# A change to a kernel

A Trainium2 kernel in raw Bass. Each change is traced through the code before it is run; then its result is given, and at the end why.

## The inputs

From the reference program:

~~~python
kernel_name = 'mk_audio_tower_d1_tok_audfeat256_r4_9af0e5'
~~~

The reference program's inputs, by name, type and shape:

~~~text
x: float32 [128, 125, 64]
L0_tok_w: float32 [5, 1, 64]
L0_tok_b: float32 [64]
L0_tok_gamma: float32 [64]
L0_tok_beta: float32 [64]
L0_tok_alpha: float32 [64]
L0_attn_A_log: float32 [16]
L0_attn_D_param: float32 [64]
L0_attn_scale: float32 [64]
L0_attn_W_dt: float32 [64, 64]
L0_attn_b_dt: float32 [64]
L0_attn_W_B: float32 [16, 64]
L0_attn_b_B: float32 [16]
L0_attn_W_C: float32 [16, 64]
L0_attn_b_C: float32 [16]
L0_ffn_Wr: float32 [64, 64]
L0_ffn_br: float32 [64]
L0_ffn_W1: float32 [64, 64, 128]
L0_ffn_b1: float32 [64, 128]
L0_ffn_W2: float32 [64, 128, 64]
L0_ffn_b2: float32 [64, 64]
~~~

## The kernel

This version passes the check below. Parts that the changes do not touch are left out, as marked.

~~~python
from contextlib import ExitStack
import concourse.bass as bass
from concourse import mybir
F32 = mybir.dt.float32
I32 = mybir.dt.int32
U32 = mybir.dt.uint32
ALU = mybir.AluOpType
ACT = mybir.ActivationFunctionType
ET = mybir.EngineType
AX_X = mybir.AxisListType.X
P = 128
T_IN = 125
C = 64
TAPS = 5
L = 63
GL = 7
NG = L // GL
CHUNKS = 3
GPC = NG // CHUNKS
CL = GL * GPC
SL = 16
NSL = -(-L // SL)
PL = 8
NPL = -(-L // PL)
PUT = 3
PN = 2
N = 16
S = L + 1
DC = 16
NDC = C // DC
U = DC * S
BANK = 512
E = 64
HID = 128
TOK = P * L
ROW = 68
TILES = L + E - 1
PAIRS = TILES // 2
# ... lines 39 to 45 stand in the diff
DT_RESTART = 1e18
NPROJ = C + 2 * N
H_CR, HCP_CR, ADD_CR, G_CR, H2_CR = 4, 2, 2, 1, 1
RING = 4
WRING = 7
YRING = 4
WROW = HID + C + 1
OUT = 3 * C
CQ = -(-L // 8)
IDS = 32
def slab(n):
# ... lines 57 to 62 stand in the diff
    return k + 1 - dve_upto(k)
class Chain:
    def __init__(self, eng, sem, at=0):
        self.eng, self.sem, self.at = eng, sem, at
    def link(self, ins):
        ins.then_inc(self.sem, 1)
        self.at = self.at + 1
        self.eng.wait_ge(self.sem, self.at)
def build(nc, x, w, b, gamma, beta, alpha, A_log, D_param, scale, W_dt, b_dt, W_B, b_B, W_C, b_C,
          Wr, br, W1, b1, W2, b2, out):
# ... lines 73 to 75 left out
    with ExitStack() as ctx:
        def sb(name, shape, dt=F32):
            return ctx.enter_context(nc.sbuf_tensor(name, shape, dt))
        def sem(name):
            return ctx.enter_context(nc.semaphore(name))
        XPAIRS = L + 2
        x_w1 = sb("x_w1", [P, XPAIRS * P])
        hg = sb("hg", [P, L, C])
        xp1 = sb("xp1", [P, L, ROW])
        dt_t = sb("dt_t", [P, C * S])
        xt = sb("xt", [P, XPAIRS * P])
        us_lg = sb("us_lg", [P, C * S])
        bc = sb("bc", [P, 2 * N, S])
        w_ring = sb("w_ring", [P, 4, U])
        hh_ring = sb("hh_ring", [P, 5, U])
        ident = sb("ident", [P, P])
        ident2 = sb("ident2", [P, C])
        ones = sb("ones", [P, P])
        tri = sb("tri", [P, P])
        wconv = sb("wconv", [P, 3, C])
        wcol = sb("wcol", [P, 3])
# ... lines 97 to 103 stand in the diff
        eps = sb("eps", [P, 3])
        stats = sb("stats", [P, NG, 6])
        gn = sb("gn", [P, 5])
        pad_rows = sb("pad_rows", [P, 2 * UNIT * C])
        mx = sb("mx", [P, L, 8])
        mi = sb("mi", [P, L, 8], U32)
# ... lines 110 to 116 stand in the diff
        lsm = sb("lsm", [P, 7, L])
        gate2 = sb("gate2", [P, L])
        row_i = sb("row_i", [P, 4, L], I32)
        slot_i = sb("slot_i", [P, 2, L], I32)
        tile_no_i = sb("tile_no_i", [P, 1], I32)
        tile_no = sb("tile_no", [P, 1])
# ... lines 123 to 125 left out
        uT = xt[0:C + 1, 0:3 * GL * P].rearrange("p (k n) -> p k n", k=3)
        dt = dt_t[:, :]
        up = xt[:, C * S:2 * C * S]
        us3 = us_lg[:, :].rearrange("p (d s) -> p d s", s=S)
        logits = us_lg[:, 0:L * E].rearrange("p (l e) -> p l e", e=E)
        hh_flat = hh_ring[:, :, :].rearrange("p k n -> p (k n)")
        gtmp = hh_flat[:, 0:2 * SL * C].rearrange("p (k l d) -> p k l d", k=2, d=C)
        h_gamma = xt[:, 0:L * C].rearrange("p (l d) -> p l d", d=C)
# ... lines 134 to 146 stand in the diff
        w_in = x_w1[:, 0:o].rearrange("p (k t n) -> p k t n", k=WRING, n=WROW)
        rows_in = x_w1[:, o:o + RING * UNIT * P].rearrange("p (k q n) -> p k q n", k=RING, n=P)
        o += RING * UNIT * P
        xT_e = x_w1[:, o:o + 2 * P].rearrange("p (k n) -> p k n", k=2)
        o += 2 * P
        hT_e = x_w1[:, o:o + 4 * P].rearrange("p (k t n) -> p k t n", k=2, n=P)
        o += 4 * P
        y_e = x_w1[:, o:o + YRING * 2 * C].rearrange("p (k t d) -> p k t d", k=YRING, d=C)
        y1 = xt[:, 0:L * C].rearrange("p (l d) -> p l d", d=C)
        y2 = xt[:, L * C:2 * L * C].rearrange("p (l d) -> p l d", d=C)
        ps = ctx.enter_context(nc.psum_tensor("ps", [P, 8, BANK], F32))
        def banks(a, n):
            return ps[:, a:a + n, :].rearrange("p k n -> p (k n)")
        s_x = [sem(f"s_x{g}") for g in range(NG)]
# ... lines 161 to 165 left out
        s_moew = sem("s_moew")
        s_pack = sem("s_pack")
        s_padw = sem("s_padw")
        s_zero = sem("s_zero")
# ... lines 170 to 179 left out
        s_dve = sem("s_dve")
# ... lines 181 to 194 left out
        s_uTc = sem("s_uTc")
# ... lines 196 to 210 left out
        s_h = sem("s_h")
        s_hcv = sem("s_hcv")
        s_hcp = sem("s_hcp")
        s_skip = sem("s_skip")
        s_add = sem("s_add")
# ... lines 216 to 221 stand in the diff
        s_stat = sem("s_stat")
        s_std = sem("s_std")
        s_nmr = sem("s_nmr")
        s_ln2 = sem("s_ln2")
        s_cnt = sem("s_cnt")
        s_tot = sem("s_tot")
# ... lines 228 to 231 left out
        s_slot = sem("s_slot")
        s_disp = [sem(f"s_disp{k}") for k in range(2)]
# ... lines 234 to 243 left out
        s_yl = [[sem(f"s_yl{k}_{g}") for g in range(NG)] for k in range(2)]
# ... lines 245 to 256 left out
        def settle(eng):
            eng.sem_inc(s_settled, 1)
# ... lines 259 to 264 left out
        def _(sp):
            flat = x.rearrange("b t c -> b (t c)")
            cut = [0] + [min((2 * GL * (g + 1) + 2), T_IN) for g in range(NG - 1)] + [T_IN]
            sp.dma_start(wcol[0:C, 0:1], w[4, 0, :].rearrange("(c a) -> c a", a=1)).then_inc(s_wcol, 16)
            for g in range(NG):
                a, z = cut[g] * C, cut[g + 1] * C
                sp.dma_start(x_w1[:, P + a:P + z], flat[:, a:z]).then_inc(s_x[g], 16)
            for v in range(2):
                half = slice(v * C, (v + 1) * C)
                sp.dma_start(wst[0:C, half], W_dt).then_inc(s_wproj, 16)
                sp.dma_start(wst[C:C + N, half], W_B).then_inc(s_wproj, 16)
                sp.dma_start(wst[C + N:NPROJ, half], W_C).then_inc(s_wproj, 16)
            for g in range(NG):
                sp.wait_ge(s_x[g], 16)
                sp.sem_inc(s_xready, 1)
            sp.wait_ge(s_pool, 5)
            for k in range(2):
                sp.dma_start(sorted_rows[k].rearrange("(p j t) r -> p j (t r)", p=P, t=2 * UNIT),
                             pad_rows[:, :].unsqueeze(1).broadcast_to([P, UNITS, 2 * UNIT * C])
                             ).then_inc(s_padw, 16)
            for k in range(2):
# ... lines 286 to 293 stand in the diff
            sp.dma_start(packed[:, :, HID + C:WROW], b1.unsqueeze(2), allow_slow_non_contiguous=True).then_inc(s_pack, 16)
            sp.wait_ge(s_zero, 7)
            for t in range(2):
                sp.dma_start(b2w[t * C:(t + 1) * C, t * C:(t + 1) * C], b2).then_inc(s_b2, 16)
            def load_weights(h, q, es):
                n = h * PAIRS + q
                if n >= WRING:
                    sp.wait_ge(s_yb, n - WRING + 1)
                for t in range(2):
                    sp.dma_start(w_in[:, n % WRING, t, :], packed[bass.ds(es[t], 1), :, :].rearrange("a p n -> (a p) n")
                                 ).then_inc(s_win[n % WRING], 16)
            def load_rows(h, u):
                n = h * UNITS + u
                if n >= RING:
                    g, v = (n - RING) // UNITS, (n - RING) % UNITS
                    sp.wait_ge(s_rT, g * PAIRS + min(UNIT * (v + 1), PAIRS))
# ... lines 310 to 312 left out
            sp.wait_ge(s_pack, 16 * 4)
            sp.wait_ge(s_xT, NG)
            u = 0
            for n in range(2 * PAIRS):
                h, q = n // PAIRS, n % PAIRS
                ahead = min(n - WRING + 2 + 2 * UNIT, 2 * PAIRS - 1)
                while n >= WRING and u <= unit_of(ahead) and (u < UNITS or n >= PAIRS):
                    if u % UNITS == 0:
                        sp.wait_ge(s_disp[u // UNITS], 16 * L)
                    load_rows(u // UNITS, u % UNITS)
                    u = u + 1
                if q == 0:
                    sp.wait_ge(s_tei, h + 1)
# ... lines 326 to 329 left out
            for g in range(NG):
                sp.wait_ge(s_fin, g + 1)
                sp.dma_start(out[:, g * GL:(g + 1) * GL, :], hg[:, g * GL:(g + 1) * GL, :]
                             ).then_inc(s_out, 16)
            sp.wait_ge(s_out, 16 * NG)
        @block.gpsimd
        def _(pool):
# ... lines 337 to 353 left out
            for g in range(NG):
                span = slice(GL * g, GL * (g + 1))
# ... lines 356 to 363 left out
            def normalise(g):
                m = slice(eight(g).stop - PN, eight(g).stop)
                scale, shift = (lsm[:, i, m].unsqueeze(2).broadcast_to([P, PN, C]) for i in (5, 6))
                pool.wait_ge(s_nm, PL * g // SL + 1)
                ch.link(pool.tensor_tensor(xn[:, m, :], hg[:, m, :], scale, ALU.mult))
                pool.tensor_tensor(xn[:, m, :], xn[:, m, :], shift, ALU.add).then_inc(s_lnq, 1)
            def scaled(n):
                m = slab(n)
                pool.wait_ge(s_ln, min(2 * n + 2, NPL))
                pool.wait_ge(s_lnq, min(2 * n + 2, NPL))
# ... lines 374 to 387 left out
            def make_w(c, k):
                if k == 0:
                    pool.wait_ge(s_up, c + 1)
                pool.wait_ge(s_h, c * N + k + 1)
                settle(pool)
                pool.tensor_tensor(w_ring[:, k % 4, :].rearrange("p (d s) -> p d s", s=S),
                                   up3[:, bass.ds(c * DC, DC), :],
                                   bc[:, k:k + 1, :].broadcast_to([P, DC, S]), ALU.mult).then_inc(s_w, 1)
            def chunk(c, last):
                for k in range(N):
# ... lines 398 to 401 left out
                    if not (last and k == N - 1):
                        pool.wait_ge(s_h, c * N + k + 1 + H_CR)
                        pool.wait_ge(s_add, c * (N + 1) + k + ADD_CR)
                        pool.tensor_tensor(hc_buf(k), h_buf(k),
                                           bc[:, N + k:N + k + 1, :].broadcast_to([P, DC, S]),
                                           ALU.mult).then_inc(s_hcp, 1)
            pool.wait_ge(s_bdiv, 1)
            make_w(0, 0)
            pool.wait_ge(s_up, 2)
            make_w(0, 1)
            pool.wait_ge(s_up, NDC)
# ... lines 413 to 429 stand in the diff
                for l in range(L):
                    pool.indirect_dma_start(
                        out=y[:, l, :], out_offset=None, in_=expert_out[k],
                        in_offset=bass.IndirectOffsetOnAxis(ap=slot_i[:, k, l:l + 1], axis=0)
                    ).then_inc(s_yl[k][l // GL], 16)
        @block.tensor
        def _(pe):
            def x_transposes(g, k):
                pe.wait_ge(s_xready, g + 1)
                t = banks(2 * k, 2)
                for j in range(GL):
                    last = pe.transpose(t[:, j * P:(j + 1) * P],
                                        x_w1[:, (GL * g + 1 + j) * P:(GL * g + 2 + j) * P], ident[:, :])
                last.then_inc(s_xT, 1)
            def conv(g, k):
                o = ps[:, 6 + [0, 1, 0][k], :]
                for j in range(GL + 2):
                    lo, hi = max(j - 2, 0), min(j, GL - 1)
                    m = lo - (j - 2)
                    last = pe.matmul(o[:, lo * C:(hi + 1) * C], xt[:, (GL * g + j) * P:(GL * g + j + 1) * P],
                                     wconv[:, m:m + hi - lo + 1, :],
                                     start=(j == 0), stop=(j == GL + 1), skip_group_check=True)
                last.then_inc(s_conv, 1)
            pe.wait_ge(s_ident, 1)
            pe.wait_ge(s_zero, 4)
# ... lines 455 to 457 left out
            for g in range(NG):
# ... lines 459 to 463 left out
                pe.wait_ge(s_xTc, min(g + 2, NG))
# ... lines 465 to 468 left out
            pe.transpose(ps[:, 0, 0:NPROJ], wst[:, :], ident[0:NPROJ, 0:NPROJ]).then_inc(s_wT, 1)
            pe.wait_ge(s_wcat, 2)
            pe.wait_ge(s_zero, 6)
            pe.wait_ge(s_y, NG)
            def project(g):
                pe.wait_ge(s_uTc, g + 1)
                if g >= 2:
                    pe.wait_ge(s_projc, g - 1)
                for j in range(PL // 2):
                    a = NPROJ * 2 * (j % 2)
                    last = pe.matmul(ps[:, 4 + 2 * (g % 2) + j // 2, a:a + 2 * NPROJ], uP[:, g % PUT, j * P:(j + 1) * P],
                                     wcat[:, :], start=True, stop=True)
                last.then_inc(s_proj, 1)
            for g in range(NPL):
                pe.wait_ge(s_ln, g + 1)
                pe.wait_ge(s_lnq, g + 1)
                if g >= 2:
                    pe.wait_ge(s_uTc, g - 1)
                for j in range(PL // 2):
                    a = (PL * g + 2 * j) * C
                    last = pe.transpose(ps[:, g % 2, j * P:(j + 1) * P], xn_flat[:, a:a + P], ident[:, :])
                last.then_inc(s_uT, 1)
# ... lines 491 to 493 left out
            pe.wait_ge(s_up, NDC)
            def ssm_sums(c, last):
                pe.wait_ge(s_h2, c + H2_CR)
                half = DC // 2
                for k in range(-1, N):
                    if k < 0:
                        pe.wait_ge(s_skip, DC * (c + 1))
                    elif last and k == N - 1:
                        pe.wait_ge(s_hcv, 1)
                    else:
                        pe.wait_ge(s_hcp, c * N + k + 1 + HCP_CR)
                    buf = 4 if k < 0 else 2 + k % 2
                    for i in range(2):
                        ins = pe.matmul(ps[:, i, :], ident[:, :], hh_ring[:, buf, i * BANK:(i + 1) * BANK],
                                        start=(k < 0), stop=(k == N - 1), skip_group_check=True)
                    ins.then_inc(s_add, 1)
                    if k < 0:
                        for i in range(2):
                            pe.matmul(ps[:, i, :].rearrange("p (d s) -> p d s", s=S)[:, :, 1:S], ident[:, :],
                                      hg[:, :, bass.ds(c * DC + i * half, half)].rearrange("p l d -> p d l"),
                                      start=False, stop=False, skip_group_check=True)
# ... lines 515 to 547 stand in the diff
            def rows_T(n):
                u = unit_of(n)
                if n % PAIRS % UNIT == 0:
                    pe.wait_ge(s_rows[u % RING], 16 * (u // RING + 1))
                pe.transpose(ps[:, n % 2, 0:P], rows_in[:, u % RING, n % PAIRS % UNIT, :], ident[:, :]).then_inc(s_rT, 1)
            def hidden(n):
                pe.wait_ge(s_win[n % WRING], 32 * (n // WRING + 1))
                pe.wait_ge(s_rTc, n + 1)
                for t in range(2):
                    last = pe.matmul(ps[:, 2 + 2 * (n % 2) + t, 0:P], w_in[t * C:(t + 1) * C, n % WRING, t, 0:HID],
                                     xT_e[t * C:(t + 1) * C, n % 2, :], start=True, stop=True)
                last.then_inc(s_hid, 1)
            def outputs(n):
# ... lines 561 to 564 left out
                for t in range(2):
                    last = pe.matmul(ps[:, 6 + n % 2, t * OUT:(t + 1) * OUT], hT_e[:, n % 2, t, :],
                                     w_in[:, n % WRING, t, 0:OUT], start=True, stop=True)
                last.then_inc(s_yps, 1)
# ... lines 569 to 579 left out
            def bias_of(q):
# ... lines 581 to 583 left out
                for j in range(4):
                    last = pe.matmul(ps[:, 4 + q % 2, j * P:(j + 1) * P], cT[:, q % 2, j * P:(j + 1) * P], b2w[:, :],
                                     start=True, stop=True)
                last.then_inc(s_cb, 1)
            for q in range(CQ):
# ... lines 589 to 591 left out
                for j in range(4):
                    last = pe.transpose(ps[:, q % 2, j * P:(j + 1) * P],
                                        comb[0][:, 8 * q + 2 * j:8 * q + 2 * j + 2, :].rearrange("p l e -> p (l e)"), ident[:, :])
                last.then_inc(s_cT, 1)
# ... lines 596 to 599 left out
        def _(act):
# ... lines 601 to 630 left out
            def normalise(g):
                act.wait_ge(s_nm, PL * g // SL + 1)
                for l in range(PL * g, eight(g).stop - PN):
                    last = act.activation(xn[:, l, :], hg[:, l, :], ACT.Identity, scale=lsm[:, 5, l:l + 1],
# ... lines 635 to 664 left out
            for h in range(2):
# ... lines 666 to 669 left out
                for c in (2 * h, 2 * h + 1):
                    act.activation(r0[c], parts[c][0], ACT.Exp, scale=-1.0).then_inc(s_r0, 1)
            act.wait_ge(s_acols, 4)
            def sum_out(c):
                act.wait_ge(s_add, (c + 1) * (N + 1) + ADD_CR)
                settle(act)
                act.activation(hg[:, :, bass.ds(c * DC, DC)].rearrange("p l d -> p d l"),
                               banks(0, 2).rearrange("p (d s) -> p d s", s=S)[:, :, 1:S], ACT.Copy
                               ).then_inc(s_h2, 1)
# ... lines 679 to 685 left out
            def exps(c, behind):
                for k in range(N):
                    d = dt[:, bass.ds(c * U, U)]
                    act.wait_ge(s_g, c * N + k + G_CR)
# ... lines 690 to 692 left out
                    act.activation(banks(6, 2), d, ACT.Tanh, scale=a_exp[:, 2, k:k + 1]).then_inc(s_th, 1)
                    act.wait_ge(s_h, c * N + k - 1 + H_CR)
# ... lines 695 to 697 left out
                    act.activation(banks(2 + 2 * (k % 2), 2), d, ACT.Exp, scale=a_exp[:, 1, k:k + 1]
                                   ).then_inc(s_dA, 1)
                    if k == 2 and behind:
                        sum_out(c - 1)
                    if k == 4 and c + 1 < NDC:
                        act.wait_ge(s_add, c * (N + 1) + 1 + ADD_CR)
                    if 4 <= k < 4 + DC // 2 and c + 1 < NDC:
                        skip(c + 1, 2 * (k - 4))
# ... lines 706 to 746 stand in the diff
                act.wait_ge(s_rT, n + 1)
                act.activation(xT_e[:, n % 2, :], ps[:, n % 2, 0:P], ACT.Copy).then_inc(s_rTc, 1)
            def relu_A(n):
                act.wait_ge(s_hid, n + 1)
                if n >= 2:
                    act.wait_ge(s_yps, n - 1)
                act.activation(hT_e[:, n % 2, 0, :], ps[:, 2 + 2 * (n % 2), 0:P], ACT.Relu,
# ... lines 754 to 771 left out
            for q in range(CQ):
# ... lines 773 to 775 left out
                act.activation(cT[:, q % 2, :], ps[:, q % 2, :], ACT.Copy).then_inc(s_cTc, 1)
        @block.vector
        def _(dve):
            ch = Chain(dve, s_dve)
            dve.memset(x_w1[:, 0:P], 0.0).then_inc(s_zero, 1)
            dve.memset(xt[:, 0:P], 0.0).then_inc(s_zero, 1)
# ... lines 782 to 788 stand in the diff
                dve.sem_inc(s, n)
            dve.memset(wcol[C:P, 0:1], 0.0).then_inc(s_dve, 1)
            dve.memset(eps[:, 0:1], EPS_GN).then_inc(s_dve, 1)
            dve.memset(eps[:, 1:2], EPS_LN).then_inc(s_dve, 1)
            dve.memset(eps[:, 2:3], 1.0).then_inc(s_dve, 1)
            dve.memset(dt.rearrange("p (d s) -> p d s", s=S)[:, :, 0:1], DT_RESTART).then_inc(s_dve, 1)
            dve.memset(bc[:, :, 0:1], 0.0).then_inc(s_dve, 1)
            ch.at = 6
            ch.link(dve.memset(xn[:, L, :], 0.0))
# ... lines 798 to 804 left out
            with dve.Fori(0, CHUNKS) as c:
                for k in range(GPC):
# ... lines 807 to 809 left out
                    dve.tensor_tensor(y, ps[:, 6 + [0, 1, 0][k], 0:GL * C].rearrange("p (l d) -> p l d", d=C),
                                      vecs[:, 0:1, :].broadcast_to([P, GL, C]), ALU.add).then_inc(s_y, 1)
                    dve.wait_ge(s_y, g + 1)
                    dve.bn_stats(stats[:, bass.ds(g, 1), :].rearrange("p a s -> p (a s)"),
                                 y.rearrange("p l d -> p (l d)")).then_inc(s_dve, 1)
            ch.at = 8 + NG
            dve.wait_ge(s_dve, ch.at)
# ... lines 817 to 821 left out
            dve.tensor_scalar(ps[:, 2, C:2 * C], vecs[:, 3, :], -1.0, None, ALU.add).then_inc(s_dve, 1)
# ... lines 823 to 826 left out
            dve.wait_ge(s_hgamma, NG)
            def group_norm(n):
# ... lines 829 to 834 left out
                dve.scalar_tensor_tensor(out=t, in0=h, scalar=0.0, in1=alpha_1.broadcast_to([P, w, C]),
                                         op0=ALU.min, op1=ALU.mult).then_inc(s_neg, 1)
# ... lines 837 to 851 left out
            def factors(n):
# ... lines 853 to 855 left out
                dve.scalar_tensor_tensor(out=lsm[:, 6, m], in0=mean2[:, m], scalar=-0.5, in1=lsm[:, 5, m],
                                         op0=ALU.mult, op1=ALU.mult).then_inc(s_nm, 1)
            def projected(g):
# ... lines 859 to 861 left out
                for i, (k0, k1, w) in enumerate(cuts):
                    a = 1 + PL * g + 4 * k0
                    span = slice(a, a + (k1 - k0) * w)
                    bias = b_proj[:, :].unsqueeze(2).unsqueeze(3).broadcast_to([P, NPROJ, k1 - k0, w])
                    dve.tensor_tensor(dt3[:, :, span].rearrange("p n (k m) -> p n k m", m=w), t[:, 0:C, k0:k1, 0:w],
                                      bias[:, 0:C], ALU.add).then_inc(s_dve, 1)
                    ch.at = ch.at + 1
                    last = dve.tensor_tensor(bc[:, :, span].rearrange("p n (k m) -> p n k m", m=w), t[:, C:NPROJ, k0:k1, 0:w],
                                             bias[:, C:NPROJ], ALU.add)
                    if i + 1 < len(cuts):
                        last.then_inc(s_dve, 1)
                        ch.at = ch.at + 1
                last.then_inc(s_projc, 1)
            def magnitudes(n):
                m = slab(n)
                dve.wait_ge(s_dve, ch.at)
# ... lines 878 to 894 left out
            dve.wait_ge(s_projc, NPL)
            dve.wait_ge(s_acols, 1)
            dve.tensor_scalar(a_exp[:, 1, :], a_exp[:, 0, :], -1.0, None, ALU.mult).then_inc(s_acols, 1)
            dve.tensor_scalar(a_exp[:, 2, :], a_exp[:, 0, :], -0.5, None, ALU.mult).then_inc(s_acols, 1)
            dve.reciprocal(a_exp[:, 3, :], a_exp[:, 0, :]).then_inc(s_acols, 1)
            dve.wait_ge(s_acols, 4)
# ... lines 901 to 907 stand in the diff
                ch.link(dve.scalar_tensor_tensor(out=d, in0=d, scalar=0.0, in1=t, op0=ALU.max, op1=ALU.add))
                dve.tensor_scalar(d, d, DT_MIN, None, ALU.max).then_inc(s_dt, 1)
            dve.wait_ge(s_dt, NDC)
            for c, (t, d, v, u) in enumerate(parts):
                r = banks(6 - 2 * c, 2)
                dve.wait_ge(s_r0, c + 1)
                ch.link(dve.tensor_tensor(t, d, r, ALU.mult))
                ch.link(dve.scalar_tensor_tensor(out=r, in0=t, scalar=-2.0, in1=r, op0=ALU.add, op1=ALU.mult))
                dve.tensor_tensor(v, r, u, ALU.mult).then_inc(s_up, 1)
            def times_tanh(i, k):
# ... lines 918 to 920 left out
                dve.tensor_tensor(wv, banks(6, 2), wv, ALU.mult).then_inc(s_g, 1)
            def times_c(c, k):
                dve.wait_ge(s_h, c * N + k + 1 + H_CR)
                dve.wait_ge(s_add, c * (N + 1) + k + ADD_CR)
                dve.tensor_tensor(hc_buf(k), h_buf(k), bc[:, N + k:N + k + 1, :].broadcast_to([P, DC, S]),
                                  ALU.mult).then_inc(s_hcv, 1)
            def ssm_chunk(c, last):
                for k in range(N):
# ... lines 929 to 935 left out
                    if k + 1 < N or not last:
                        times_tanh(i + 1, k + 1)
                    dve.wait_ge(s_hcp, c * N + k - 1 + HCP_CR)
                    dve.wait_ge(s_b, i + 1)
                    dve.tensor_tensor_scan(hh_ring[:, k % 2, :], dA, wv, 0.0, ALU.mult, ALU.add
                                           ).then_inc(s_h, 1)
                if last:
                    times_c(c, N - 1)
            times_tanh(0, 0)
# ... lines 945 to 958 stand in the diff
                ch.at = ch.at + 2
                ch.link(dve.tensor_tensor(lsm[:, 1, span], even, odd, ALU.subtract))
                ch.link(dve.scalar_tensor_tensor(out=lsm[:, 1, span], in0=lsm[:, 1, span], scalar=C / 4.0,
# ... lines 962 to 1007 stand in the diff
                dve.tensor_scalar(i[:, 1], i[:, 0], 7, 2 * UNIT - 1, ALU.logical_shift_right, ALU.bitwise_and
                                  ).then_inc(s_dve, 1)
                dve.tensor_scalar(i[:, 2], i[:, 0], P - 1, 3, ALU.bitwise_and, ALU.logical_shift_left
                                  ).then_inc(s_dve, 1)
                dve.tensor_scalar(i[:, 3], i[:, 0], 10, 10, ALU.logical_shift_right, ALU.logical_shift_left
                                  ).then_inc(s_dve, 1)
                ch.at = ch.at + 3
                dve.wait_ge(s_dve, ch.at)
# ... lines 1016 to 1031 stand in the diff
                                          ALU.logical_shift_right))
                ch.link(dve.tensor_copy(tiles, small_i[:, :]))
                ch.link(dve.tensor_tensor_scan(ends, tiles, zero, 0.0, ALU.add, ALU.add))
                ch.link(dve.tensor_tensor(before, ends, tiles, ALU.subtract))
# ... lines 1036 to 1067 stand in the diff
            ch.link(dve.tensor_scalar(top[:, 4, :], top[:, 1, :], 1.0, None, ALU.add))
            ch.link(dve.reciprocal(top[:, 5, :], top[:, 4, :]))
            ch.link(dve.tensor_tensor(gate2[:, :], top[:, 1, :], top[:, 5, :], ALU.mult))
            def relu_B(n):
                dve.wait_ge(s_hid, n + 1)
                dve.tensor_scalar(hT_e[:, n % 2, 1, :], ps[:, 3 + 2 * (n % 2), 0:P],
                                  w_in[:, n % WRING, 1, HID + C:WROW], 0.0, ALU.add, ALU.max
# ... lines 1075 to 1088 left out
            for k in range(2):
                dve.memset(comb[k][:, L, :], 0.0).then_inc(s_dve, 1)
                ch.at = ch.at + 1
                for l in range(L):
                    last = dve.tensor_scalar(comb[k][:, l, :], iota_e[:, :], top[:, 2 + k, l:l + 1], gates[k][:, l:l + 1],
                                             ALU.is_equal, ALU.mult)
                    last.then_inc(s_dve, 1)
                ch.at = ch.at + L
            dve.wait_ge(s_dve, ch.at)
            for q in range(CQ):
                span = slice(8 * q, 8 * (q + 1))
                dve.tensor_tensor(comb[0][:, span, :], comb[0][:, span, :], comb[1][:, span, :], ALU.add
                                  ).then_inc(s_comb, 1)
            def gate_rows(k, g):
                span = slice(GL * g, GL * (g + 1))
# ... lines 1104 to 1137 left out
~~~

## The check

Each version is built for the chip and then run in the instruction-level simulator with its race detector on. The run must end, and the outputs must be finite and agree with the reference within bounds. A version can fail by a data race, a semaphore race, a deadlock, NaN or inf, wrong values, a read of memory that it has not written, or a refusal by the build. The simulator fills memory that was never written with NaN and refuses most reads of bytes that still belong to an earlier tile.

## Change 1, to the kernel above

~~~diff
--- before.py
+++ after.py
@@ -39,7 +39,12 @@
 UNIT = 4
 UNITS = -(-PAIRS // UNIT)
 UROWS = 2 * UNIT * P
-CUTS = (0, 1, 4, NG)
+QG = 8
+NQ = -(-L // QG)
+QCUTS = (0, 1, 4, NQ)
+PARTS = ((0, 8), (8, 24), (24, 40), (40, L))
+RUNS = ((0, 32), (32, 56), (56, L))
+QN = 3
 EPS_GN = 0.001
 EPS_LN = 1e-05
 DT_MIN = 1e-19
@@ -57,6 +62,12 @@
     return slice(SL * n, min(SL * (n + 1), L))
 def eight(g):
     return slice(PL * g, min(PL * (g + 1), L))
+def span_of(g):
+    return slice(QG * g, min(QG * (g + 1), L))
+def part_of(g):
+    return [QG * g < z for a, z in PARTS].index(True)
+def run_of(g):
+    return [QG * g < z for a, z in RUNS].index(True)
 def unit_of(n):
     return (n // PAIRS) * UNITS + (n % PAIRS) // UNIT
 def pool_upto(k):
@@ -97,7 +108,8 @@
         wst = sb("wst", [NPROJ, 2 * C])
         wcat = sb("wcat", [P, 2 * NPROJ])
         b_proj = sb("b_proj", [P, NPROJ])
-        wr = sb("wr", [C + 1, P])
+        wr = sb("wr", [P, P])
+        br_b = sb("br_b", [P, E])
         vecs = sb("vecs", [P, 6, C])
         a_log = sb("a_log", [P, N])
         a_exp = sb("a_exp", [P, 4, N])
@@ -110,7 +122,7 @@
         top = sb("top", [P, 7, L])
         iota_e = sb("iota_e", [P, E])
         iota_e_i = sb("iota_e_i", [P, E], I32)
-        seg = sb("seg", [P, 3, CHUNKS, E])
+        seg = sb("seg", [P, 2, len(RUNS), E])
         small = sb("small", [P, 7, E])
         small_i = sb("small_i", [P, E], I32)
         lstat = sb("lstat", [P, L, 6])
@@ -134,13 +146,15 @@
         xn_flat = xp1[:, :, :].rearrange("p l r -> p (l r)")
         xn = xn_flat[:, 0:(L + 1) * C].rearrange("p (l d) -> p l d", d=C)
         uP = x_w1[:, 0:PUT * PL // 2 * P].rearrange("p (k n) -> p k n", k=PUT)
-        mask = [v.rearrange("p (c e l) -> p c e l", c=CHUNKS, l=CL)
-                for v in (hh_flat[:, 0:E * L], xt[:, C * S:C * S + E * L])]
+        def runs(v):
+            return [v[:, E * a:E * z].rearrange("p (e l) -> p e l", e=E) for a, z in RUNS]
+        mask = [runs(v) for v in (hh_flat[:, 0:E * L], xt[:, C * S:C * S + E * L])]
         w_flat = w_ring[:, :, :].rearrange("p k n -> p (k n)")
         tmp = w_flat
         tmp3 = tmp.rearrange("p (d s) -> p d s", s=S)
         dt3 = dt.rearrange("p (d s) -> p d s", s=S)
-        rank = [v.rearrange("p (c e l) -> p c e l", c=CHUNKS, l=CL) for v in (w_flat[:, 0:E * L], xt[:, 0:E * L])]
+        rank = [runs(v) for v in (w_flat[:, 0:E * L], xt[:, 0:E * L])]
+        nT = xt[:, 0:3 * BANK].rearrange("p (k n) -> p k n", k=3)
         comb = [v.rearrange("p (l e) -> p l e", e=E) for v in (us_lg[:, 0:(L + 1) * E], hh_flat[:, 0:(L + 1) * E])]
         cT = w_flat[:, 0:2 * BANK].rearrange("p (k n) -> p k n", k=2)
         o = WRING * 2 * WROW
@@ -216,6 +230,8 @@
         s_h2 = sem("s_h2")
         s_lg = sem("s_lg")
         s_lgc = sem("s_lgc")
+        s_lgr = sem("s_lgr")
+        s_ln2q = sem("s_ln2q")
         s_ediff = sem("s_ediff")
         s_eexp = sem("s_eexp")
         s_gate = sem("s_gate")
@@ -286,8 +302,10 @@
                 sp.dma_start(expert_out[k].rearrange("(u p t) d -> u p t d", p=P, t=2 * UNIT)[UNITS - 1, :, TILES % (2 * UNIT):, :],
                              pad_rows[:, 0:(2 * UNIT - TILES % (2 * UNIT)) * C].rearrange("p (t d) -> p t d", d=C)
                              ).then_inc(s_padw, 16)
-            sp.dma_start(wr[0:C, 0:E], Wr).then_inc(s_moew, 16)
-            sp.dma_start(wr[C:C + 1, 0:E], br.rearrange("(a e) -> a e", a=1)).then_inc(s_moew, 16)
+            sp.wait_ge(s_zero, 6)
+            for t in range(2):
+                sp.dma_start(wr[t * C:(t + 1) * C, t * E:(t + 1) * E], Wr).then_inc(s_moew, 16)
+            sp.dma_start(br_b[:, :], br.rearrange("(a e) -> a e", a=1).broadcast_to([P, E])).then_inc(s_moew, 16)
             for s in range(2):
                 sp.dma_start(packed[:, s * C:(s + 1) * C, 0:HID], W1).then_inc(s_pack, 16)
             sp.dma_start(packed[:, :, HID:HID + C], W2).then_inc(s_pack, 16)
@@ -413,17 +431,31 @@
             with pool.Fori(0, NDC - 1) as c:
                 chunk(c, False)
             chunk(NDC - 1, True)
+            pool.wait_ge(s_moew, 16 * 3)
+            def normalise2(g):
+                m = slice(span_of(g).stop - QN, span_of(g).stop)
+                scale, shift = (lsm[:, i, m].unsqueeze(2).broadcast_to([P, QN, C]) for i in (5, 6))
+                pool.wait_ge(s_nmr, part_of(g) + 1)
+                ch.link(pool.tensor_tensor(xn[:, m, :], hg[:, m, :], scale, ALU.mult))
+                pool.tensor_tensor(xn[:, m, :], xn[:, m, :], shift, ALU.add).then_inc(s_ln2q, 1)
+            def add_bias(g):
+                v = logits[:, span_of(g), :]
+                pool.wait_ge(s_lgr, g + 1)
+                pool.tensor_tensor(v, v, br_b[:, :].unsqueeze(1).broadcast_to([P, v.shape[1], E]), ALU.add
+                                   ).then_inc(s_lgc, 1)
+            normalise2(0)
+            for g in range(1, NQ):
+                normalise2(g)
+                add_bias(g - 1)
+            add_bias(NQ - 1)
             pool.wait_ge(s_padw, 64)
             for k in range(2):
                 for l in range(L):
-                    if l % GL == 0:
-                        if k == 0:
-                            pool.wait_ge(s_ln2, l // GL + 1)
-                    if l % GL == 0 and l // GL in CUTS:
-                        pool.wait_ge(s_slot, (len(CUTS) - 1) * k + 1 + CUTS.index(l // GL))
+                    if l % QG == 0 and l // QG in QCUTS:
+                        pool.wait_ge(s_slot, (len(QCUTS) - 1) * k + 1 + QCUTS.index(l // QG))
                     pool.indirect_dma_start(
                         out=sorted_rows[k], out_offset=bass.IndirectOffsetOnAxis(ap=slot_i[:, k, l:l + 1], axis=0),
-                        in_=xp1[:, l, 0:C], in_offset=None).then_inc(s_disp[k], 16)
+                        in_=xn[:, l, :], in_offset=None).then_inc(s_disp[k], 16)
             for k, y in enumerate((y1, y2)):
                 for j in range(YRING):
                     pool.wait_ge(s_st[j], 16 * (((k + 1) * PAIRS + YRING - 1 - j) // YRING))
@@ -515,33 +547,39 @@
             with pe.Fori(0, NDC - 1) as c:
                 ssm_sums(c, False)
             ssm_sums(NDC - 1, True)
-            pe.wait_ge(s_moew, 16 * 2)
-            pe.wait_ge(s_h2, NDC + H2_CR)
+            pe.wait_ge(s_moew, 16 * 3)
+            pe.wait_ge(s_h2, NDC - 1 + len(PARTS) + H2_CR)
             def logits_of(g):
                 pe.wait_ge(s_uTc, NPL + g + 1)
                 if g >= 2:
-                    pe.wait_ge(s_lgc, g - 1)
-                t = banks(4 + 2 * (g % 2), 2)
-                for j in range(GL):
-                    last = pe.matmul(t[:, j * P:(j + 1) * P], uT[:, g % GPC, j * P:(j + 1) * P], wr[:, :],
+                    pe.wait_ge(s_lgr, g - 1)
+                for j in range(QG // 2):
+                    last = pe.matmul(ps[:, 4 + g % 2, j * P:(j + 1) * P], nT[:, g % 3, j * P:(j + 1) * P], wr[:, :],
                                      start=True, stop=True)
                 last.then_inc(s_lg, 1)
-            for g in range(NG):
+            for g in range(NQ):
                 pe.wait_ge(s_ln2, g + 1)
+                pe.wait_ge(s_ln2q, g + 1)
                 if g >= 2:
                     pe.wait_ge(s_uTc, NPL + g - 1)
-                t = banks(2 * (g % 2), 2)
-                for j in range(GL):
-                    last = pe.transpose(t[0:C + 1, j * P:(j + 1) * P], xp1[:, g * GL + j, 0:C + 1], ident[:, :])
+                for j in range(QG // 2):
+                    l = QG * g + 2 * j
+                    last = pe.transpose(ps[:, g % 2, j * P:(j + 1) * P], xn[:, l:l + 2, :].rearrange("p l d -> p (l d)"),
+                                        ident[:, :])
                 last.then_inc(s_uT, 1)
                 if g > 0:
                     logits_of(g - 1)
-            logits_of(NG - 1)
+            logits_of(NQ - 1)
+            pe.wait_ge(s_uTc, NPL + NQ)
             for k in range(2):
-                pe.wait_ge(s_cnt, k + 1)
-                pe.wait_ge(s_uTc, NPL + NG)
-                pe.matmul(ps[:, 0, 0:E], ones[:, :], small[:, 0, :], start=True, stop=True).then_inc(s_tot, 1)
-                pe.matmul(ps[:, 1, 0:E], tri[:, :], small[:, 0, :], start=True, stop=True).then_inc(s_tot, 1)
+                for c in range(len(RUNS)):
+                    first, last = c == 0, c == len(RUNS) - 1
+                    pe.wait_ge(s_cnt, len(RUNS) * k + c + 1)
+                    one = pe.matmul(ps[:, 0, 0:E], ones[:, :], seg[:, 0, c, :], start=first, stop=last)
+                    two = pe.matmul(ps[:, 1, 0:E], tri[:, :], seg[:, 0, c, :], start=first, stop=last)
+                    if last:
+                        one.then_inc(s_tot, 1)
+                        two.then_inc(s_tot, 1)
                 pe.wait_ge(s_te, k + 1)
                 pe.transpose(ps[0:1, 2, 0:P], tile_e[:, k:k + 1], ident[:, :]).then_inc(s_teT, 1)
             pe.wait_ge(s_tei, 2)
@@ -706,41 +744,47 @@
                         skip(c + 1, 2 * (k - 4) + 1)
             for c in range(NDC):
                 exps(c, c > 0)
-            sum_out(NDC - 1)
+            act.wait_ge(s_add, NDC * (N + 1) + ADD_CR)
+            for a, z in PARTS:
+                act.activation(hg[:, a:z, (NDC - 1) * DC:C].rearrange("p l d -> p d l"),
+                               banks(0, 2).rearrange("p (d s) -> p d s", s=S)[:, :, 1 + a:1 + z], ACT.Copy
+                               ).then_inc(s_h2, 1)
             def std(c):
-                span = slice(CL * c, CL * (c + 1))
+                span = slice(*PARTS[c])
                 act.wait_ge(s_stat, c + 1)
                 act.activation(lsm[:, 4, span], lsm[:, 3, span], ACT.Sqrt, scale=1.0 / C, bias=eps[:, 1:2]
                                ).then_inc(s_std, 1)
             def norm(g):
-                act.wait_ge(s_nmr, g // GPC + 1)
-                for l in range(GL * g, GL * (g + 1)):
-                    last = act.activation(xp1[:, l, 0:C], hg[:, l, :], ACT.Identity, scale=lsm[:, 5, l:l + 1],
+                act.wait_ge(s_nmr, part_of(g) + 1)
+                for l in range(QG * g, span_of(g).stop - QN):
+                    last = act.activation(xn[:, l, :], hg[:, l, :], ACT.Identity, scale=lsm[:, 5, l:l + 1],
                                           bias=lsm[:, 6, l:l + 1])
                 last.then_inc(s_ln2, 1)
-            def uT2_copy(g):
+            def nT_copy(g):
                 act.wait_ge(s_uT, NPL + g + 1)
-                if g >= GPC:
-                    act.wait_ge(s_lg, g - GPC + 1)
-                act.activation(uT[:, g % GPC, :], banks(2 * (g % 2), 2)[0:C + 1, 0:GL * P], ACT.Copy
-                               ).then_inc(s_uTc, 1)
+                if g >= 3:
+                    act.wait_ge(s_lg, g - 2)
+                act.activation(nT[:, g % 3, :], ps[:, g % 2, :], ACT.Copy).then_inc(s_uTc, 1)
             def logits_copy(g):
+                n = span_of(g).stop - QG * g
                 act.wait_ge(s_lg, g + 1)
-                act.activation(logits[:, GL * g:GL * (g + 1), :],
-                               banks(4 + 2 * (g % 2), 2)[:, 0:GL * P].rearrange("p (l n) -> p l n", n=P)[:, :, 0:E],
-                               ACT.Copy
-                               ).then_inc(s_lgc, 1)
+                act.activation(logits[:, span_of(g), :], ps[:, 4 + g % 2, 0:n * E].rearrange("p (l e) -> p l e", e=E),
+                               ACT.Copy).then_inc(s_lgr, 1)
             std(0)
             norm(0)
-            for g in range(NG + 1):
-                if g % GPC == 0 and g // GPC + 1 < CHUNKS:
-                    std(g // GPC + 1)
-                if g + 1 < NG:
-                    norm(g + 1)
-                if g < NG:
-                    uT2_copy(g)
-                if g > 0:
-                    logits_copy(g - 1)
+            std(1)
+            nT_copy(0)
+            logits_copy(0)
+            norm(1)
+            std(2)
+            nT_copy(1)
+            for g in range(2, NQ):
+                norm(g)
+                if g == 3:
+                    std(3)
+                logits_copy(g - 1)
+                nT_copy(g)
+            logits_copy(NQ - 1)
             act.wait_ge(s_ediff, 1)
             act.activation(top[:, 1, :], top[:, 0, :], ACT.Exp).then_inc(s_eexp, 1)
             def xT_copy(n):
@@ -782,7 +826,7 @@
             dve.memset(xt[:, (L + 1) * P:(L + 2) * P], 0.0).then_inc(s_zero, 1)
             dve.memset(x_w1[:, P + T_IN * C:(L + 2) * P], 0.0).then_inc(s_zero, 1)
             dve.memset(wcat[:, :], 0.0).then_inc(s_zero, 1)
-            dve.memset(wr[:, E:P], 0.0).then_inc(s_zero, 1)
+            dve.memset(wr[:, :], 0.0).then_inc(s_zero, 1)
             dve.memset(b2w[:, :], 0.0).then_inc(s_zero, 1)
             for s, n in ((s_h, H_CR), (s_hcp, HCP_CR), (s_g, G_CR), (s_h2, H2_CR),
                          (s_add, ADD_CR)):
@@ -901,7 +945,6 @@
             dve.tensor_tensor(bc[:, 0:N, :], bc[:, 0:N, :], a_exp[:, 3, :].unsqueeze(2).broadcast_to([P, N, S]),
                               ALU.mult).then_inc(s_bdiv, 1)
             dve.wait_ge(s_us, NSL)
-            ch.link(dve.memset(xp1[:, :, C:C + 1], 1.0))
             parts = [[v[:, c * U:(c + 1) * U] for v in (tmp, dt, up, us_lg)] for c in range(NDC)]
             for c, (t, d, v, u) in enumerate(parts):
                 dve.wait_ge(s_lnp, c + 1)
@@ -945,14 +988,17 @@
             with dve.Fori(0, NDC - 1) as c:
                 ssm_chunk(c, False)
             ssm_chunk(NDC - 1, True)
-            dve.wait_ge(s_h2, NDC + H2_CR)
             dve.wait_ge(s_consts, 3)
+            iota_p, zero_p = ps[:, 6, 0:E], ps[:, 6, E:E + 1]
+            base_p = ps[:, 3, 0:len(RUNS) * E].rearrange("p (c e) -> p c e", e=E)
             def stats_of(c):
-                for l in range(CL * c, CL * (c + 1)):
+                a, z = PARTS[c]
+                dve.wait_ge(s_h2, NDC - 1 + c + 1 + H2_CR)
+                for l in range(a, z):
                     dve.bn_stats(lstat[:, l, :], hg[:, l, :]).then_inc(s_dve, 1)
-                ch.at = ch.at + CL
+                ch.at = ch.at + z - a
                 dve.wait_ge(s_dve, ch.at)
-                span = slice(CL * c, CL * (c + 1))
+                span = slice(a, z)
                 even, odd = lstat[:, span, 1], lstat[:, span, 4]
                 dve.tensor_tensor(lsm[:, 0, span], even, odd, ALU.add).then_inc(s_dve, 1)
                 dve.tensor_tensor(lsm[:, 2, span], lstat[:, span, 2], lstat[:, span, 5], ALU.add).then_inc(s_dve, 1)
@@ -962,46 +1008,54 @@
                                                  in1=lsm[:, 1, span], op0=ALU.mult, op1=ALU.mult))
                 dve.tensor_tensor(lsm[:, 3, span], lsm[:, 1, span], lsm[:, 2, span], ALU.add).then_inc(s_stat, 1)
             def scales_of(c):
-                span = slice(CL * c, CL * (c + 1))
+                span = slice(*PARTS[c])
                 dve.wait_ge(s_std, c + 1)
                 ch.link(dve.reciprocal(lsm[:, 5, span], lsm[:, 4, span]))
                 dve.scalar_tensor_tensor(out=lsm[:, 6, span], in0=lsm[:, 0, span], scalar=-0.5, in1=lsm[:, 5, span],
                                          op0=ALU.mult, op1=ALU.mult).then_inc(s_nmr, 1)
-            stats_of(0)
-            for c in range(CHUNKS):
-                if c + 1 < CHUNKS:
-                    stats_of(c + 1)
-                scales_of(c)
             dve.tensor_copy(iota_e[:, :], iota_e_i[:, :]).then_inc(s_dve, 1)
             dve.tensor_copy(tile_no[:, :], tile_no_i[:, :]).then_inc(s_dve, 1)
             ch.at = ch.at + 2
+            stats_of(0)
+            ch.link(dve.tensor_copy(iota_p, iota_e[:, :]))
+            ch.link(dve.memset(zero_p, 0.0))
+            scales_of(0)
+            stats_of(1)
+            scales_of(1)
+            stats_of(2)
+            cnt, base = (seg[:, i] for i in range(2))
+            tot01, tiles, ends, before, zero, under = (small[:, i, :] for i in range(6))
+            ch.link(dve.memset(zero, 0.0))
             def rank_of(k, c):
-                span = slice(CL * c, CL * (c + 1))
-                ch.link(dve.tensor_copy(top[:, 2 + k, span], mi[:, span, k]))
-                m = mask[k][:, c]
-                flat = m.rearrange("p e l -> p (e l)")
-                iota, other = (iota_e[:, :], flat) if k == 0 else (iota_p, zero_p.broadcast_to([P, E * CL]))
-                ch.link(dve.tensor_tensor(m, iota.unsqueeze(2).broadcast_to([P, E, CL]),
-                                          top[:, 2 + k:3 + k, span].broadcast_to([P, E, CL]), ALU.is_equal))
-                ch.link(dve.tensor_tensor_scan(rank[k][:, c].rearrange("p e l -> p (e l)"), flat, other, 0.0,
-                                               ALU.add, ALU.max if k == 0 else ALU.add))
-            def choose(c):
-                for g in range(GPC * c, GPC * (c + 1)):
-                    dve.wait_ge(s_lgc, g + 1)
-                    for l in range(GL * g, GL * (g + 1)):
-                        dve.max(mx[:, l, :], logits[:, l, :]).then_inc(s_dve, 1)
-                    ch.at = ch.at + GL
-                    dve.wait_ge(s_dve, ch.at)
-                    for l in range(GL * g, GL * (g + 1)):
-                        dve.max_index(mi[:, l, :], mx[:, l, :], logits[:, l, :]).then_inc(s_dve, 1)
-                    ch.at = ch.at + GL
+                a, z = RUNS[c]
+                n = z - a
+                ch.link(dve.tensor_copy(top[:, 2 + k, a:z], mi[:, a:z, k]))
+                m, r = mask[k][c], rank[k][c]
+                ch.link(dve.tensor_tensor(m, iota_p.unsqueeze(2).broadcast_to([P, E, n]),
+                                          top[:, 2 + k:3 + k, a:z].broadcast_to([P, E, n]), ALU.is_equal))
+                ch.link(dve.tensor_tensor_scan(r.rearrange("p e l -> p (e l)"), m.rearrange("p e l -> p (e l)"),
+                                               zero_p.broadcast_to([P, E * n]), 0.0, ALU.add, ALU.add))
+                dve.tensor_copy(cnt[:, c, 0:1], r[:, 0:1, n - 1]).then_inc(s_dve, 1)
+                dve.tensor_tensor(cnt[:, c, 1:E], r[:, 1:E, n - 1], r[:, 0:E - 1, n - 1], ALU.subtract).then_inc(s_dve, 1)
+                ch.at = ch.at + 2
                 dve.wait_ge(s_dve, ch.at)
-                rank_of(0, c)
-            upto, cnt, base = (seg[:, i] for i in range(3))
-            tot, tot01, tiles, ends, before, zero, under = (small[:, i, :] for i in range(7))
-            ch.link(dve.memset(zero, 0.0))
-            iota_p, zero_p = ps[:, 6, 0:E], ps[:, 6, E:E + 1]
-            base_p = ps[:, 3, 0:CHUNKS * E].rearrange("p (c e) -> p c e", e=E)
+                dve.sem_inc(s_cnt, 1)
+                ch.link(dve.tensor_tensor(base[:, c], cnt[:, c], r[:, :, n - 1], ALU.subtract))
+                if c > 0:
+                    ch.link(dve.tensor_tensor(base[:, c], base[:, c], cnt[:, 0] if c == 1 else tot01, ALU.add))
+                if c == 1:
+                    ch.link(dve.tensor_tensor(tot01, cnt[:, 0], cnt[:, 1], ALU.add))
+            def choose(g):
+                v = span_of(g)
+                dve.wait_ge(s_lgc, g + 1)
+                for l in range(v.start, v.stop):
+                    dve.max(mx[:, l, :], logits[:, l, :]).then_inc(s_dve, 1)
+                ch.at = ch.at + v.stop - v.start
+                dve.wait_ge(s_dve, ch.at)
+                for l in range(v.start, v.stop):
+                    dve.max_index(mi[:, l, :], mx[:, l, :], logits[:, l, :]).then_inc(s_dve, 1)
+                ch.at = ch.at + v.stop - v.start
+                dve.wait_ge(s_dve, ch.at)
             def rows_of(k, a, z):
                 i = row_i[:, :, a:z]
                 ch.link(dve.tensor_copy(i[:, 0], top[:, 6, a:z]))
@@ -1016,16 +1070,6 @@
                 ch.link(dve.tensor_tensor(i[:, 1], i[:, 1], i[:, 2], ALU.bitwise_or))
                 dve.tensor_tensor(slot_i[:, k, a:z], i[:, 1], i[:, 3], ALU.bitwise_or).then_inc(s_slot, 1)
             def place(k):
-                ch.link(dve.tensor_copy(upto, rank[k][:, :, :, CL - 1]))
-                dve.tensor_copy(cnt[:, :, 0:1], upto[:, :, 0:1]).then_inc(s_dve, 1)
-                ch.at = ch.at + 1
-                ch.link(dve.tensor_tensor(cnt[:, :, 1:E], upto[:, :, 1:E], upto[:, :, 0:E - 1], ALU.subtract))
-                ch.link(dve.tensor_tensor(tot01, cnt[:, 0], cnt[:, 1], ALU.add))
-                dve.tensor_tensor(tot, tot01, cnt[:, 2], ALU.add).then_inc(s_cnt, 1)
-                ch.link(dve.tensor_tensor(base, cnt, upto, ALU.subtract))
-                dve.tensor_tensor(base[:, 1], base[:, 1], cnt[:, 0], ALU.add).then_inc(s_dve, 1)
-                dve.tensor_tensor(base[:, 2], base[:, 2], tot01, ALU.add).then_inc(s_dve, 1)
-                ch.at = ch.at + 2
                 dve.wait_ge(s_tot, 2 * k + 2)
                 ch.link(dve.tensor_scalar(small_i[:, :], ps[:, 0, 0:E], float(P - 1), None, ALU.add))
                 ch.link(dve.tensor_scalar(small_i[:, :], small_i[:, :], P.bit_length() - 1, None,
@@ -1036,32 +1080,38 @@
                 ch.link(dve.scalar_tensor_tensor(out=before, in0=before, scalar=float(P), in1=ps[:, 1, 0:E],
                                                  op0=ALU.mult, op1=ALU.add))
                 ch.link(dve.scalar_tensor_tensor(out=base_p, in0=base, scalar=-1.0,
-                                                 in1=before.unsqueeze(1).broadcast_to([P, CHUNKS, E]),
+                                                 in1=before.unsqueeze(1).broadcast_to([P, len(RUNS), E]),
                                                  op0=ALU.add, op1=ALU.add))
-                for g in range(NG):
-                    c, a = g // GPC, GL * (g % GPC)
-                    m = mask[k][:, c, :, a:a + GL]
-                    span = slice(GL * g, GL * (g + 1))
-                    r = ps[:, 4 + g % 2, 0:E * GL].rearrange("p (e l) -> p e l", l=GL)
-                    ch.link(dve.tensor_tensor(r, base_p[:, c].unsqueeze(2).broadcast_to([P, E, GL]),
-                                              rank[k][:, c, :, a:a + GL], ALU.add))
+                for g in range(NQ):
+                    v = span_of(g)
+                    c, n = run_of(g), v.stop - v.start
+                    a = v.start - RUNS[c][0]
+                    m = mask[k][c][:, :, a:a + n]
+                    r = ps[:, 4 + g % 2, 0:E * n].rearrange("p (e l) -> p e l", l=n)
+                    ch.link(dve.tensor_tensor(r, base_p[:, c].unsqueeze(2).broadcast_to([P, E, n]),
+                                              rank[k][c][:, :, a:a + n], ALU.add))
                     ch.link(dve.tensor_tensor(m, r, m, ALU.mult))
-                    ch.link(dve.tensor_reduce(top[:, 6, span], m.rearrange("p e l -> p l e"), AX_X, ALU.add))
-                    if g + 1 in CUTS[1:]:
-                        rows_of(k, GL * CUTS[CUTS.index(g + 1) - 1], GL * (g + 1))
+                    ch.link(dve.tensor_reduce(top[:, 6, v], m.rearrange("p e l -> p l e"), AX_X, ALU.add))
+                    if g + 1 in QCUTS:
+                        rows_of(k, QG * QCUTS[QCUTS.index(g + 1) - 1], v.stop)
                 ch.link(dve.tensor_scalar(under, ends, tile_no[:, 0:1], None, ALU.is_le))
                 dve.tensor_reduce(tile_e[:, k:k + 1], under, AX_X, ALU.add).then_inc(s_te, 1)
                 dve.wait_ge(s_teT, k + 1)
                 dve.tensor_scalar(te[:, k * P:(k + 1) * P], ps[0:1, 2, 0:P], float(E - 1), None, ALU.min
                                   ).then_inc(s_tei, 1)
-                dve.wait_ge(s_slot, (len(CUTS) - 1) * (k + 1))
-            for c in range(CHUNKS):
-                choose(c)
-            ch.link(dve.tensor_copy(iota_p, iota_e[:, :]))
-            ch.link(dve.memset(zero_p, 0.0))
+                dve.wait_ge(s_slot, (len(QCUTS) - 1) * (k + 1))
+            for g in range(NQ):
+                choose(g)
+                if g == 0:
+                    scales_of(2)
+                    stats_of(3)
+                if g == 1:
+                    scales_of(3)
+                if span_of(g).stop == RUNS[run_of(g)][1]:
+                    rank_of(0, run_of(g))
             place(0)
             dve.tensor_tensor(top[:, 0, :], mx[:, :, 1], mx[:, :, 0], ALU.subtract).then_inc(s_ediff, 1)
-            for c in range(CHUNKS):
+            for c in range(len(RUNS)):
                 rank_of(1, c)
             place(1)
             dve.wait_ge(s_eexp, 1)
~~~

### Trace

1. The hunks in order.
   - Constants: `CUTS` gives way to `QG=8`, `NQ=8`, `QCUTS=(0,1,4,8)`, four `PARTS`, three `RUNS`, `QN=3`.
   - Helpers: `span_of`, `part_of`, `run_of`.
   - SBUF: `wr` becomes `[128,128]`, `br_b [128,64]` is new, `seg` becomes `[P,2,3,E]`.
   - Views: `mask` and `rank` become lists per run; `nT = xt[:, 0:1536]`.
   - Semaphores: `s_lgr` and `s_ln2q` are new.
   - SP: waits `s_zero` 6, loads block-diagonal `wr` and broadcast `br_b` (`s_moew` to 48).
   - Pool: `normalise2`, `add_bias`; dispatch reads `xn`, and the `s_ln2` wait is gone.
   - PE: router transposes and matmuls for two positions each, on banks 0/1 and 4/5; count matmuls accumulate over runs.
   - ACT: the last `sum_out` is split into four; a new order of `std`, `norm`, `nT_copy`, `logits_copy`.
   - DVE: whole `wr` memset; the ones column is removed; `stats_of`, `scales_of`, `rank_of`, `choose` and `place` are regrouped.

2. Constants. 63 positions give spans 0-8, 8-16, up to 56-63, so `NQ` = 8. `part_of` is 0 for g=0, 1 for g=1,2, 2 for g=3,4, and 3 for g=5,6,7. `run_of` is 0 for g=0..3, 1 for g=4..6, 2 for g=7. No span straddles a part or a run.

3. Space. `br_b` adds 256 bytes per partition. `wr` keeps 512 bytes in the free dimension. `seg` falls from 2304 to 1536 bytes. The total does not grow.

4. Could the `wr` load land before its memset? The listed zero memsets are `x_w1`, `xt`, `xt`, `x_w1`, `wcat`, `wr`, `b2w`, so `wr` is sixth, and `sp.wait_ge(s_zero, 6)` precedes both DMAs. PE waits `s_moew` 16*3, the sum of the three loads. Pool waits the same before reading `br_b`. These writes are ordered.

5. The `s_h2` count. It starts at the credit 1. `sum_out(c - 1)` runs for c = 1, 2, 3 and brings it to 4; the four parts bring it to 8. PE waits `NDC - 1 + len(PARTS) + H2_CR` = 3+4+1 = 8 before transposing into banks 0 and 1, so ACT has finished reading them. `stats_of(c)` waits 5, 6, 7, 8 for c = 0..3. Every value is reachable.

6. LayerNorm 2, first group. ACT issues `std(0)`, which waits `s_stat` 1 from `stats_of(0)`. DVE then runs `scales_of(0)`, giving `s_nmr` = 1. ACT `norm(0)` writes positions 0..4 and raises `s_ln2` to 1. Pool `normalise2(0)` writes positions 5..7 and raises `s_ln2q` to 1. PE at g=0 passes both waits, transposes four pairs into bank 0, and raises `s_uT` by one to NPL+1. At g=0 `if g > 0` is false, so no matmul is issued in this trip.

7. ACT continues with `std(1)`, which waits `s_stat` 2. DVE issues `stats_of(1)` after `scales_of(0)`, and its wait is `s_h2` 6, already available. `std(1)` passes. `nT_copy(0)` waits `s_uT >= NPL + 1`, met by step 6, and raises `s_uTc` to NPL+1. The next ACT instruction is from `logits_copy(0)`, whose first instruction is `act.wait_ge(s_lg, g + 1)`, that is `s_lg >= 1`.

8. Who raises `s_lg` to 1? Only `last.then_inc(s_lg, 1)` in `logits_of`. `logits_of(0)` stands in the PE trip g=1, at its end. That trip opens with `pe.wait_ge(s_ln2, g + 1)`, that is `s_ln2 >= 2`, and PE issues its stream in program order, so the matmuls for group 0 cannot be reached before that wait passes.

9. Who raises `s_ln2` to 2? The only printed increment is `last.then_inc(s_ln2, 1)` in ACT's `norm`; `norm(0)` gave 1. The ACT lines read `nT_copy(0)`, `logits_copy(0)`, `norm(1)`, so `norm(1)` is issued after the wait `s_lg >= 1`. The ACT stream sits on that wait. PE needs `norm(1)` before `logits_of(0)`, and ACT needs `logits_of(0)` before `norm(1)`.

10. Could a credit open the ring? The credit loop seeds `s_h`, `s_hcp`, `s_g`, `s_h2` and `s_add` only; neither `s_ln2` nor `s_lg` is in it. Could Pool supply the missing count? `normalise2(1)` raises `s_ln2q`, a different semaphore. Nothing printed breaks the cycle. The Trainium skill's overview states that each engine has its own instruction stream and meets the others only through semaphores, so no other engine can skip ACT past its wait.

11. The other engines at that point. DVE completes `scales_of(1)` and `stats_of(2)`, then waits in `choose(0)` for `s_lgc` 1. Pool finishes `normalise2(1)` and waits in `add_bias(0)` for `s_lgr` 1, which `logits_copy(0)` would give. SP waits for weights or dispatch that never come. All five streams end blocked.

12. For contrast, a middle trip: ACT at g=4 issues `norm(4)`, then `logits_copy(3)`, then `nT_copy(4)`. PE at g=4 needs `s_ln2` 5, which `norm(4)` gives before the wait of `logits_copy(3)`. That part of the order would work; only the prologue puts `logits_copy(0)` ahead of `norm(1)`.

13. Races behind the block. Dispatch without `s_ln2`: `s_slot` follows `choose`, which follows `s_lgc`, `s_lgr`, `s_lg`, and the PE waits on `s_ln2` and `s_ln2q`, so the order would hold transitively. `cnt[:, c]` for k=1 is rewritten after `place(0)` waited `s_tot` 2, when PE has read it. The PSUM operands `iota_p`, `zero_p` and `base_p` are used by VectorE only, one PSUM tensor input per instruction, and Pool touches none.

14. Before the block, could anything else fail first? `nT` first gets written by `nT_copy(0)` over old `xt` bytes; PE passed all SSM sums by then. `iota_p` goes to bank 6 after `stats_of(0)`, when DVE has consumed the last tanh. The pad row `xn[:, L, :]` is zeroed near the start, and no later printed write names it. No earlier fault appears.

15. Weighing. The cycle ACT `logits_copy(0)` → PE `logits_of(0)` → PE wait on `s_ln2` 2 → ACT `norm(1)` is fixed by program order and holds on every schedule. No possible race ranks above it. The forecast is that the run stops in the router's first group with every engine waiting.

Verdict before the run: it deadlocks (chance of passing: 3 in 100).

### Result

The version deadlocked.

~~~text
DeadlockException: Deadlock detected!
simulate(): machine quiescent with 41 timeline(s) still parked — deadlock:
  core 0 I-137: parked on SemWait { wait: SyncWait { sync_type: semaphore, id: 181, ant_name: Some("s_tei"), wait_mode: sem_ge_imm, wait_value: Some(1), wait_reg: None }, receive_overhead_ns: 0 }
  core 0 I-2494: parked on SemWait { wait: SyncWait { sync_type: semaphore, id: 167, ant_name: Some("s_lgr"), wait_mode: sem_ge_imm, wait_value: Some(1), wait_reg: None }, receive_overhead_ns: 35 }
  core 0 I-3761: parked on SemWait { wait: SyncWait { sync_type: semaphore, id: 175, ant_name: Some("s_ln2"), wait_mode: sem_ge_imm, wait_value: Some(2), wait_reg: None }, receive_overhead_ns: 12 }
[cut]
~~~

## Trying a fix

Steps 8 and 9 found this fault. I-3761 parked on `s_ln2` 2 is PE's trip 1, and I-2494 on `s_lgr` 1 is Pool's `add_bias(0)`. The repair tried issues `norm(1)` before `logits_copy(0)`; the excerpt is cut before any `s_lg` wait.

~~~diff
--- before.py
+++ after.py
@@ -775,6 +775,6 @@
             std(1)
             nT_copy(0)
+            norm(1)
             logits_copy(0)
-            norm(1)
             std(2)
             nT_copy(1)
~~~

`norm(1)` needs `s_nmr` 2, which `std(1)` and `scales_of(1)` supply. PE trip 1 then reaches `logits_of(0)`, and `logits_copy(0)` frees Pool and DVE. `std(2)` precedes `norm(3)`, so `scales_of(2)` after `choose(0)` is fed; `std(3)` likewise. No count or space changes. The remaining risk is a fault past the old stop: the counts accumulated per run, the pad row, or a left-out use of `s_settled`. Traced on the printed lines, these appear sound, so a pass is likely. Chance of passing: 85 in 100.

The patched version passed the check.

The pass confirms that putting `norm(1)` ahead of `logits_copy(0)` cures the deadlock, in the simulator only, since the patched version was not run on a chip. The two swapped lines add no wait and keep every part of the change. Group 0's logits copy now stands behind `norm(1)`, as the later trips already do, so no other place needs mending. The forecast's `s_settled` risk was a guess at left-out lines. The run reports no fault there.

## Why change 1 failed

The rule is that no wait may stand in its stream ahead of an instruction that must run before the increment it waits for can be issued. It comes from the code's semaphore order. The Trainium skill's big-picture page adds that each engine has its own instruction stream, synchronized only through semaphores. The old ACT loop issued `norm(g + 1)` before `logits_copy(g - 1)`, so the same PE placement was safe there. A chip would hang too (not run).

The trace in hindsight. The forecast before the run was right, and steps 7 to 9 decided it. The message bears out the PE wait and the Pool wait of step 11.

Step 11 is false in "SP waits for weights or dispatch that never come". At n = 0 the row loop is skipped because `n >= WRING` fails, and `q == 0` leads to `sp.wait_ge(s_tei, h + 1)`. SP therefore parks on `s_tei` 1, as I-137 shows.

The count 3+4+1 = 8 for `s_h2` in step 5 holds. Steps 13 and 14 concern code that the patched version also has. It passed the check, which settles their doubts for the simulator only.

To carry over. When a change reorders one engine's software-pipelined prologue, walk the first two trips against the partner engine's stream: each wait must be met by an increment that its producer can issue without needing anything queued behind that wait.
